# A change to a kernel

A Trainium2 kernel in raw Bass. Each change is traced through the code before it is run; then its result is given, and at the end why.

## The inputs

From the reference program:

~~~python
kernel_name = 'mk_seq_postln_d4_jaxref_r8_9b6edc'
~~~

The reference program's inputs, by name, type and shape:

~~~text
L0_attn_hidden_states: float32 [2, 512, 512]
L0_attn_w_qkv: float32 [768, 512]
L0_attn_b_qkv: float32 [768]
L0_attn_w_dense: float32 [512, 512]
L0_attn_b_dense: float32 [512]
L0_ffn_Wq: float32 [64, 512]
L0_ffn_Wr: float32 [48, 64]
L0_ffn_aux_keys: float32 [128, 64]
L0_ffn_aux_values: float32 [128, 512]
L0_ffn_Wvd: float32 [32, 512]
L0_ffn_Wvu: float32 [512, 32]
L0_ffn_Wu1: float32 [128, 512]
L0_ffn_bu1: float32 [128]
L0_ffn_Wu2: float32 [1, 128]
L0_ffn_bu2: float32 [1]
L0_ffn_gate_w1: float32 []
L0_ffn_gate_bias: float32 []
L0_ffn_log_rel: float32 [128]
L1_attn_Wq: float32 [4096, 512]
L1_attn_Wk: float32 [1024, 512]
L1_attn_Wv: float32 [1024, 512]
L1_attn_Wo: float32 [512, 4096]
L1_ffn_Wg: float32 [1376, 512]
L1_ffn_Wu: float32 [1376, 512]
L1_ffn_Wd: float32 [512, 1376]
L1_ffn_ag: float32 [1376]
L1_ffn_au: float32 [1376]
L1_ffn_ad: float32 [512]
L2_attn_Wq: float32 [512, 512]
L2_attn_bq: float32 [512]
L2_attn_Wk: float32 [512, 512]
L2_attn_bk: float32 [512]
L2_attn_Wv: float32 [512, 512]
L2_attn_bv: float32 [512]
L2_attn_Wo: float32 [512, 512]
L2_attn_bo: float32 [512]
L2_ffn_gate_w: float32 [8, 512]
L2_ffn_base_w: float32 [512, 512]
L2_ffn_base_b: float32 [512]
L2_ffn_lora_A: float32 [8, 16, 512]
L2_ffn_lora_B: float32 [8, 512, 16]
L3_attn_wq: float32 [512, 512]
L3_attn_wk: float32 [512, 128]
L3_attn_wv: float32 [512, 128]
L3_attn_wo: float32 [512, 512]
L3_ffn_w1q: float32 [1376, 128]
L3_ffn_a1: float32 [2, 512]
L3_ffn_b1: float32 [1376, 2]
L3_ffn_w3q: float32 [1376, 128]
L3_ffn_a3: float32 [2, 512]
L3_ffn_b3: float32 [1376, 2]
L3_ffn_w2q: float32 [512, 344]
L3_ffn_a2: float32 [2, 1376]
L3_ffn_b2: float32 [512, 2]
~~~

## The kernel

This version passes the check below. Parts that the changes do not touch are left out, as marked.

~~~python
from contextlib import ExitStack
import numpy as np
import concourse.bass as bass
from concourse import mybir
F32 = mybir.dt.float32
BF16 = mybir.dt.bfloat16
F32R = mybir.dt.float32r
U32 = mybir.dt.uint32
ALU = mybir.AluOpType
ACT = mybir.ActivationFunctionType
AX = mybir.AxisListType
P = 128
NB = 2
T = 512
# ... lines 15 to 20 left out
NH, HD = 32, 16
GROUPS = 8
SR = 6 * HD
MR = 3
# ... lines 25 to 32 left out
    def __init__(self, sem, name, per=0):
        self.sem, self.name, self.per, self.total = sem, name, per, 0
# ... lines 35 to 40 left out
class PerBatch:
    def __init__(self, both):
        self.both = both
    def __getitem__(self, key):
        return self.both[(key[0], Signal.batch) + key[1:]]
class Share:
    def __init__(self, whole, before):
        self.whole, self.sem, self.before = whole, whole.sem, before
    def at(self, n):
        return self.before + n
class Steps:
    def __init__(self, eng, sig):
        self.eng, self.sig, self.n = eng, sig, 0
    def done(self, ins):
        self.n += 1
        ins.then_inc(self.sig.sem, 1)
        return self.n
    def wait(self, n=None):
        self.eng.wait_ge(self.sig.sem, self.n if n is None else n)
# ... lines 60 to 62 left out
def build(nc, d, out):
    ctx = ExitStack()
    sigs = {}
    def sig(name, per=0):
        sigs[name] = Signal(ctx.enter_context(nc.semaphore(name)), name, per)
        return sigs[name]
    def sb(name, shape, dt=F32, where=None):
        return (where or ctx).enter_context(nc.sbuf_tensor(name, shape, dt))
    with ctx:
        PS = ctx.enter_context(nc.psum_tensor("PS", [P, 8, 512], F32))
# ... lines 73 to 83 left out
        S = sb("S", [P, 2, D])
# ... lines 85 to 94 left out
        XLs = ExitStack()
# ... lines 96 to 98 left out
        XLs.close()
        WC = sb("WC", [P, 4640])
        S_const = sig("const_loaded")
        S_w0, S_w0o, S_w2, S_w3 = sig("w0_loaded"), sig("w0o_loaded"), sig("w2_loaded"), sig("w3_loaded")
        S_f0, S_b2, S_f2, S_f3 = sig("f0_w_loaded"), sig("b2_loaded"), sig("f2_w_loaded"), sig("f3_w_loaded")
        S_x = [sig("x%d_loaded" % b) for b in range(NB)]
        S_xT = [sig("xT%d_loaded" % b) for b in range(NB)]
        S_bar = sig("stage_done")
        S_store = sig("x_stored")
        S_step = sig("vector_step")
# ... lines 109 to 114 left out
        start = sig("constants_ready")
# ... lines 116 to 126 left out
        s_tail = {k: sig("tail_" + k) for k in TAIL}
        class Tail(Stage):
# ... lines 129 to 145 left out
            def turn(self, pe, u, ps):
                pe.wait_ge(self.s_x.sem, self.s_x.at(u + 1))
                for c in range(NC):
                    x = pe.transpose(ps[:, c * P:(c + 1) * P], self.XB[:, u, c * P:(c + 1) * P], ident[:, :])
# ... lines 150 to 178 left out
                    st.link(dve.scalar_tensor_tensor(src, self.XB[:, t, :], self.times, y, ALU.mult, ALU.add))
                    if self.add_t is not None:
                        st.link(dve.tensor_tensor(src, src, self.add_t, ALU.add))
                else:
                    src = self.XB[:, t, :]
                st.link(dve.bn_stats(stat[:, t % 2, :], src))
                st.link(dve.bn_aggr(mv[:, t % 2, :], stat[:, t % 2, :]))
                dve.tensor_scalar(ve[:, t % 2, :], mv[:, t % 2, 1:2], EPS, None, ALU.add)\
                   .then_inc(self.s_v.sem, 1)
            def finish(self, dve, u):
                dve.wait_ge(self.s_r.sem, self.s_r.at(u + 1))
                src = S[:, u % 2, :] if self.y or self.y_done else self.XB[:, u, :]
                dve.tensor_scalar(self.XB[:, u, :], src, mv[:, u % 2, 0:1], rstd[:, u % 2, :],
                                  ALU.subtract, ALU.mult).then_inc(self.s_x.sem, 1)
            def vector(self, dve, st):
                for t in range(NT + 1):
                    if t < NT:
                        self.mean(dve, st, t, PS[:, self.y_bank(t), :] if self.y else
                                  PS[:, 4 + t, :] if self.y_done else None)
                    if t >= 1:
                        self.finish(dve, t - 1)
                dve.wait_ge(self.s_x.sem, self.s_x.at(NT))
            def root(self, pool, t):
                pool.wait_ge(self.s_v.sem, self.s_v.at(t + 1))
                self.slot_free(pool, t)
                pool.tensor_tensor(rstd[:, t % 2, :], ve[:, t % 2, :], halfneg[:, :], ALU.pow)\
                    .then_inc(self.s_r.sem, 1)
            def gpsimd(self, pool):
                for t in range(NT):
                    self.root(pool, t)
            def take(self, act, t, ps):
                act.wait_ge(self.s_tp.sem, self.s_tp.at(t + 1))
                act.copy(self.XT[:, :, t * P:(t + 1) * P], ps.rearrange("p (c q) -> p c q", c=NC))\
                   .then_inc(self.s_t.sem, 1)
            def scalar(self, act):
                for t in range(0 if self.last else NT):
                    self.take(act, t, PS[:, self.t_bank(t), :])
        L1 = ExitStack()
        XHa = sb("XHa", [P, NC, T], F32R, L1)
        A1H = sb("A1H", [P, NC, 256], F32R, L1)
        A1L = sb("A1L", [P, NC, 256], F32R, L1)
        B1H = sb("B1H", [P, NC, 384], F32R, L1)
        B1L = sb("B1L", [P, NC, 384], F32R, L1)
        TAB = sb("TAB", [P, 4, T], F32, L1)
        XHb = sb("XHb", [P, NC, T], F32R, L1)
        kT = sb("kT", [P, 2, T], F32, L1)
        V1 = sb("V1", [P, NT, P], F32, L1)
        qT = sb("qT", [P, 3, T], F32, L1)
        RA = sb("RA", [P, 2, T], F32, L1)
        RB = sb("RB", [P, 2, T], F32, L1)
        PR = sb("PR", [P, 2, SCOLS], F32, L1)
        PRT = sb("PRT", [P, 2, NT, T], F32, L1)
        OTH = sb("OTH", [P, GQ, T], F32R, L1)
        OTL = sb("OTL", [P, GQ, T], F32R, L1)
        NX = sb("NX", [P, 2, NT], F32, L1)
        SM = sb("SM", [P, 2, NT], F32, L1)
        RCP = sb("RCP", [P, 2, NT], F32, L1)
        Wo1H = sb("Wo1H", [P, GQ, D], F32R, L1)
        Wo1L = sb("Wo1L", [P, GQ, D], F32R, L1)
        L1.close()
        WA = sb("WA", [P, 8192])
        s_lv, s_lvd = sig("variance_ready"), sig("logvar_ready")
        def variances(dve, st, b):
            for t in range(NT):
                st.done(dve.bn_stats(VST[:, NT * b + t, :], XBB[:, b, t, :]))
            st.wait()
            for t in range(NT):
                dve.bn_aggr(VV[:, NT * b + t, :], VST[:, NT * b + t, :]).then_inc(s_lv.sem, 1)
        A16 = ExitStack()
        KQ = sb("KQ", [P, 48, T], BF16, A16)
        PB = sb("PB", [P, PBS, T], F32, A16)
        CTX = sb("CTX", [P, 2, NT, P], F32, A16)
        OT = sb("OT", [P, T], F32, A16)
        HI = sb("HI", [P, 3, T], BF16, A16)
        MID = sb("MID", [P, 3, T], BF16, A16)
        LOW = sb("LOW", [P, 3, T], BF16, A16)
        REST = sb("REST", [P, 2, T], F32, A16)
        NM = sb("NM", [P, 2, 16], F32, A16)
        NMR = sb("NMR", [P, 16], F32, A16)
        NM3 = sb("NM3", [P, 2, MR * 16], BF16, A16)
        NMT = sb("NMT", [MR * 16, 2, P], BF16, A16)
        RC = sb("RC", [P, NT, 4], F32, A16)
        A16.close()
        r16 = WB[:, 0:4096].rearrange("p (k n) -> p k n", n=T)
        rope_cos, rope_sin = r16[:, 0, :], r16[:, 1, :]
        ROT_A, ROT_B, ROT = r16[:, 2:4, :], r16[:, 4:6, :], r16[:, 6:8, :]
        V_few = WC[:, 2304:3520].rearrange("p (b t n) -> p b t n", b=NB, t=NT)
        V_all = WB[:, 0:4480].rearrange("p (b t n) -> p b t n", b=NB, t=NT)
        AUX = 6
        s16 = {k: sig("a16_" + k) for k in (
            "ones_loaded proj_psum v_psum v_ready pads_ready turned rotated hi_ready rest_ready mid_ready lo_ready "
            "rows0_loaded rows1_loaded rows2_loaded scores_ready max_ready max_step max_parts maxT_psum maxT_ready "
            "max0_loaded max1_loaded scoresT_ready exp_ready probs_ready pv_ready outT_ready out_psum ctx_ready "
            "ctxT_psum ctxT_ready biased").split()}
        class Attention16(Stage):
            def __init__(self, W, Wo, nkv, scale, loaded, cols=None, vbias=None, rope=False, bo=None,
                         bias_loaded=None):
                self.W, self.Wo, self.scale, self.loaded, self.bias_loaded = W, Wo, scale, loaded, bias_loaded
                self.nkv, self.rep, self.wide = nkv, NH // nkv, nkv == NH
                self.cols, self.vbias, self.rope, self.bo = cols, vbias, rope, bo
                self.slots = 24 if self.wide else 32
                self.VA = V_all if self.wide else V_few
                one = [(0, "k", 0), (0, "q", 0), (0, "k", 1), (0, "q", 1), (0, "k", 2), (0, "q", 2), (0, "k", 3),
                       (0, "q", 3)] if self.wide else [(0, "k", 0), (0, "q", 0), (0, "q", 1), (0, "q", 2), (0, "q", 3)]
                self.chunks = one + [(1, kind, i) for _, kind, i in one]
                self.each = len(one)
                self.banks = (0, 1, 2, 3, 4, 5, AUX, 7) if self.wide else (4, AUX, 2, 5, AUX)
                self.begun = 0 if rope else 4 if self.wide else 2
                self.late = {3: 8, 4: 9, 5: 10, 6: 11, 7: 12, 8: 13, 9: 14, 10: 15} if self.wide else \
                    {1: 5, 2: 6, 4: 7, 6: 8, 8: 9}
                self.lag = 1 if self.wide else 3 if rope else 2
                self.out_step = 11 if self.wide else 10
                M, V = len(self.chunks), NB * NT if self.wide else NB
                events = dict(
                    ones_loaded=16, proj_psum=M, v_psum=V, v_ready=V,
                    pads_ready=2, turned=M if rope else 0, rotated=M if rope else 0, hi_ready=M, rest_ready=M,
                    mid_ready=M, lo_ready=M, rows0_loaded=96 * len(range(0, M, 3)),
                    rows1_loaded=96 * len(range(1, M, 3)), rows2_loaded=96 * len(range(2, M, 3)),
                    scores_ready=96, max_ready=96, max_step=48, max_parts=16, maxT_psum=16, maxT_ready=16,
                    max0_loaded=128, max1_loaded=128, scoresT_ready=160, exp_ready=160, probs_ready=160, pv_ready=48,
                    outT_ready=16, out_psum=16, ctx_ready=16, ctxT_psum=8, ctxT_ready=8,
                    biased=NB * NT if bo is not None else 0)
                self.on = {k: s16[k].claim(n) for k, n in events.items()}
                self.on["taken"] = self.on["turned" if rope else "rest_ready"]
                self.tails = [Tail(b, self.y_tile, banks=True, biased=self.on["biased"] if bo is not None else None)
                              for b in range(NB)]
                self.b = 0
                self.aux = None
            def rows(self, m):
                share = self.on["rows%d_loaded" % (m % 3)]
                return share.sem, share.at(96 * (m // 3 + 1))
            def row_chunks(self, G):
                b, c = divmod(G // 2, NC)
                if self.wide:
                    return self.each * b + 2 * c, self.each * b + 2 * c + 1
                return self.each * b, self.each * b + 1 + c
            def query(self, G, h):
                return (G // 2 % 3 if self.wide else G // 2 % NC) * 8 + G % 2 * 4 + h
            def key(self, G, h):
                return 24 + self.query(G, h) if self.wide else 32 + G
            def bias(self, m, p=slice(0, P)):
                b, kind, i = self.chunks[m]
                n = i if kind == "q" else 4 + i
                return self.cols[p, n:n + 1]
            def bank(self, m):
                return self.banks[m] if m < self.each else AUX
            def project(self, pe, m, c):
                on = self.on
                b, kind, i = self.chunks[m]
                at = P * i + (D if kind == "k" else 0)
                if c == 0 and m >= 6 and self.bank(m) == AUX:
                    pe.wait_ge(*self.aux)
                if c == 0 and m < 8 and self.wide and m in (4, 5):
                    pe.wait_ge(on["v_ready"].sem, on["v_ready"].at(m - 3))
                if c == 0 and m == 7 and self.wide:
                    pe.wait_ge(on["v_ready"].sem, on["v_ready"].at(4))
                if c == 0 and m == 4 and not self.wide:
                    pe.wait_ge(on["taken"].sem, on["taken"].at(2))
                if c == 0 and m == 5 and not self.wide:
                    pe.wait_ge(*self.aux)
                    if self.rope:
                        pe.wait_ge(S_xT[b].sem, 16)
                x = pe.matmul(PS[:, self.bank(m), :], self.W[:, c, at:at + P], XTT[:, b, c, :],
                              start=(c == 0), stop=(c == NC - 1))
                if c == NC - 1:
                    x.then_inc(s16["proj_psum"].sem, 1)
                    if self.bank(m) == AUX:
                        self.aux = on["taken"].sem, on["taken"].at(m + 1)
            def project_v(self, pe, b, t, c):
                on, n = self.on, self.nkv * HD
                at = D + n
                bank = AUX if b else 4 + t if self.wide else 7
                if b and c == 0 and (self.wide or t == 0):
                    pe.wait_ge(*self.aux)
                ps = PS[:, bank, :] if self.wide else PS[:, bank, t * P:(t + 1) * P]
                x = pe.matmul(ps, XTT[:, b, c, t * P:(t + 1) * P], self.W[:, c, at:at + n],
                              start=(c == 0), stop=(c == NC - 1))
                if c == NC - 1 and (self.wide or t == NT - 1):
                    x.then_inc(s16["v_psum"].sem, 1)
                    if bank == AUX:
                        self.aux = on["v_ready"].sem, on["v_ready"].at(NT * b + t + 1 if self.wide else b + 1)
            def scores(self, pe, G, a):
                on, u = self.on, 6 * G + a
                b = 2 * (u % 2)
                if u >= 2:
                    pe.wait_ge(on["max_ready"].sem, on["max_ready"].at(u - 1))
                elif self.wide:
                    pe.wait_ge(on["taken"].sem, on["taken"].at(2 * u + 2))
                else:
                    pe.wait_ge(on["taken"].sem, on["taken"].at(u + 2))
                if a == 0 and G % 2 == 0:
                    k, q = self.row_chunks(G)
                    pe.wait_ge(*self.rows(k))
                    pe.wait_ge(*self.rows(q))
                if a == 3 and G >= 1:
                    pe.wait_ge(on["maxT_ready"].sem, on["maxT_ready"].at(G))
                i, first, last = PASS1[a]
                n = (i + 1) * P
                for j, h in enumerate(range(first, last)):
                    if i == 1:
                        ps = PS[:, b + j // 2, 256 * (j % 2):256 * (j % 2) + n]
                    elif i == 0:
                        ps = PS[:, b, P * j:P * j + n]
                    else:
                        ps = PS[:, b + j, 0:n]
                    pe.matmul(ps, KQ[0:SR, self.query(G, h), i * P:(i + 1) * P],
                              KQ[0:SR, self.key(G, h), 0:n], start=True, stop=False)
                    x = pe.matmul(ps[:, n - P:n], identb[:, :], mask_qk[:, :], start=False, stop=True)
                x.then_inc(s16["scores_ready"].sem, 1)
            def max_T(self, pe, G):
                on = self.on
                pe.wait_ge(on["max_parts"].sem, on["max_parts"].at(G + 1))
                pe.transpose(PS[0:MR * 16, 3, 0:P // 2].bitcast(BF16), NM3[:, G % 2, :], identb[:, :])\
                  .then_inc(s16["maxT_psum"].sem, 1)
            def scoresT(self, pe, s, k):
                on, n = self.on, 10 * s + k
                if n >= 2:
                    pe.wait_ge(on["exp_ready"].sem, on["exp_ready"].at(n - 1))
                elif self.wide:
                    pe.wait_ge(on["taken"].sem, on["taken"].at(n + 5))
                elif n == 0:
                    pe.wait_ge(on["taken"].sem, on["taken"].at(4))
                if k == 0:
                    share = on["max%d_loaded" % (s % 2)]
                    pe.wait_ge(share.sem, share.at(16 * (s // 2 + 1)))
                if n == 0:
                    pe.wait_ge(on["ones_loaded"].sem, on["ones_loaded"].at(16))
                ps = PS[:, 4 + n % 2, :]
                if k < 4:
                    blocks = [(k, 0, 0)]
                elif k < 8:
                    blocks = [(k - 4, 1, 0), (k - 4, 3, 384)]
                else:
                    blocks = [(2 * (k - 8), 2, 0), (2 * (k - 8) + 1, 2, 256)]
                for h, j, at in blocks:
                    x = pe.matmul(ps[:, at:at + T - j * P], KQ[0:SR + MR, self.key(s, h), j * P:(j + 1) * P],
                                  KQ[0:SR + MR, self.query(s, h), j * P:T], start=True, stop=True)
                x.then_inc(s16["scoresT_ready"].sem, 1)
            def pv(self, pe, G, part):
                on, b = self.on, G // GROUPS
                if part == 0 and G == 0:
                    pe.wait_ge(on["pads_ready"].sem, on["pads_ready"].at(2))
                    if self.wide:
                        pe.wait_ge(on["taken"].sem, on["taken"].at(8))
                elif part == 0:
                    pe.wait_ge(on["ctx_ready"].sem, on["ctx_ready"].at(G))
                    if G % 2 == 0:
                        pe.wait_ge(on["ctxT_ready"].sem, on["ctxT_ready"].at(G // 2))
                if part == 0 and G % GROUPS == 0:
                    pe.wait_ge(on["v_ready"].sem, on["v_ready"].at((b + 1) * (NT if self.wide else 1)))
                pe.wait_ge(on["probs_ready"].sem, on["probs_ready"].at(10 * G + (4, 8, 10)[part]))
                for j in ((0,), (1, 3), (2,))[part]:
                    for h in range(4):
                        v = (4 * G + h) % NH // self.rep * 17
                        k, at = ((h, 0), (4 + h, 0), (8 + h // 2, 256 * (h % 2)), (4 + h, 384))[j]
                        x = pe.matmul(PS[32 * h:32 * h + 32, 7, j * P:T], self.VA[:, b, j, v:v + 32],
                                      PB[:, (10 * G + k) % PBS, at:at + T - j * P],
                                      start=(j == 0), stop=(j == 2), tile_position=(0, 32 * h))
                x.then_inc(s16["pv_ready"].sem, 1)
            def back(self, pe, G):
                on = self.on
                pe.wait_ge(on["outT_ready"].sem, on["outT_ready"].at(G + 1))
                for t in range(NT):
                    x = pe.transpose(PS[:, 7, t * P:(t + 1) * P], OT[:, t * P:(t + 1) * P], ident[:, :])
                x.then_inc(s16["out_psum"].sem, 1)
            def ctx_T(self, pe, C, bank):
                on = self.on
                pe.wait_ge(on["ctx_ready"].sem, on["ctx_ready"].at(2 * C + 2))
                for t in range(NT):
                    x = pe.transpose(PS[:, bank, t * P:(t + 1) * P], CTX[:, C % 2, t, :], ident[:, :])
                x.then_inc(s16["ctxT_psum"].sem, 1)
            def out_part(self, pe, b, t, c, bank):
                on = self.on
                pe.wait_ge(on["ctxT_ready"].sem, on["ctxT_ready"].at(NC * b + c + 1))
                return pe.matmul(PS[:, bank, :], XTT[:, b, c, t * P:(t + 1) * P], self.Wo[:, c, :],
                                 start=(c == 0), stop=(c == NC - 1))
            def y_tile(self, pe, t, ps):
                return self.out_part(pe, 1, t, NC - 1, t)
            def aside(self, pe, s, k):
                if self.wide and s == 0:
                    if k < 4:
                        self.project(pe, 6, k)
                    elif 5 <= k < 9:
                        self.project(pe, 7, k - 5)
                first = 1 if self.wide else 6
                if s in self.late and first <= k < first + NC:
                    self.project(pe, self.late[s], k - first)
                if self.wide and s in (1, 2) and 1 <= k <= 8:
                    self.project_v(pe, 1, 2 * s - 2 + (k - 1) // 4, (k - 1) % 4)
                if not self.wide and s == 3 and k >= 6:
                    for c in range(NC):
                        self.project_v(pe, 1, k - 6, c)
                t = s - self.out_step
                if 0 <= t - 2 < NT and k == 5:
                    self.turn_first(pe, t - 2)
                if 0 <= t < NT and k >= 7:
                    for c in ((0,), (1,), (2, 3))[k - 7]:
                        if c == 0:
                            pe.wait_ge(*self.aux)
                        x = self.out_part(pe, 0, t, c, AUX)
                    if k == 9:
                        x.then_inc(self.tails[0].s_y.sem, 1)
                        self.aux = self.tails[0].s_v.sem, self.tails[0].s_v.at(t + 1)
            def turn_first(self, pe, t):
                pe.wait_ge(*self.aux)
                self.tails[0].turn(pe, t, PS[:, AUX, :])
                self.aux = self.tails[0].s_t.sem, self.tails[0].s_t.at(t + 1)
            def tensor(self, pe):
                on, last = self.on, NB * GROUPS
                self.loaded(pe)
                for m in range(self.begun, 4 if self.wide else 3):
                    for c in range(NC):
                        self.project(pe, m, c)
                if not self.wide:
                    for t in range(NT):
                        for c in range(NC):
                            self.project_v(pe, 0, t, c)
                    for c in range(NC):
                        self.project(pe, 3, c)
                for G in range(2):
# ... lines 499 to 551 left out
            def take(self, dve, m):
                on, ps = self.on, PS[:, self.bank(m), :]
# ... lines 554 to 560 left out
                elif self.cols is None:
                    x = dve.tensor_tensor(REST[:, m % 2, :], ps, HI[:, m % 3, :], ALU.subtract)
                else:
                    x = dve.scalar_tensor_tensor(REST[:, m % 2, :], ps, self.bias(m), HI[:, m % 3, :],
                                                 ALU.add, ALU.subtract)
                x.then_inc(s16["rest_ready"].sem, 1)
            def turn(self, dve, m):
                on, ps = self.on, PS[:, self.bank(m), :]
# ... lines 569 to 571 left out
                lo, hi = slice(0, 64), slice(64, P)
                dve.scalar_tensor_tensor(ROT_A[:, m % 2, :], ps, self.bias(m), rope_cos, ALU.add, ALU.mult)
                dve.scalar_tensor_tensor(ROT_B[lo, m % 2, :], ps[hi], self.bias(m, hi), rope_sin[hi],
                                         ALU.add, ALU.mult)
                dve.scalar_tensor_tensor(ROT_B[hi, m % 2, :], ps[lo], self.bias(m, lo), rope_sin[lo],
                                         ALU.add, ALU.mult).then_inc(s16["turned"].sem, 1)
            def take_v(self, dve, b, t):
# ... lines 579 to 581 left out
                bank = AUX if b else 4 + t if self.wide else 7
                if self.wide:
                    va = self.VA[:, b, t, 0:n].rearrange("p (h e) -> p h e", e=17)[:, :, 0:HD]
                    ps = PS[:, bank, :].rearrange("p (h e) -> p h e", e=HD)
                    x = dve.tensor_tensor(va, ps, self.vbias.rearrange("p (h e) -> p h e", e=HD), ALU.add)
                else:
                    va = self.VA[:, b, :, 0:n].rearrange("p t (h e) -> p t h e", e=17)[:, :, :, 0:HD]
                    ps = PS[:, bank, :].rearrange("p (t h e) -> p t h e", t=NT, e=HD)
                    if self.vbias is None:
                        x = dve.tensor_copy(va, ps)
                    else:
                        vb = self.vbias.rearrange("p (h e) -> p h e", e=HD).unsqueeze(1)
                        x = dve.tensor_tensor(va, ps, vb.to_broadcast([P, NT, self.nkv, HD]), ALU.add)
                x.then_inc(s16["v_ready"].sem, 1)
            def maxima(self, dve, G, a):
# ... lines 597 to 602 left out
                i, h, _ = PASS1[a]
# ... lines 604 to 699 left out
            def split_max(self, pool, G):
# ... lines 701 to 704 left out
                nm, n3 = NM[:, G % 2, :], NM3[:, G % 2, :].rearrange("p (r n) -> p r n", r=MR)
# ... lines 706 to 772 left out
            def high(self, act, m):
# ... lines 774 to 778 left out
                if m >= 3:
                    act.wait_ge(*self.rows(m - 3))
                if self.rope:
                    x = act.copy(HI[:, m % 3, :], ROT[:, m % 2, :])
                elif self.cols is None:
                    x = act.copy(HI[:, m % 3, :], PS[:, self.bank(m), :])
                else:
                    x = act.activation(HI[:, m % 3, :], PS[:, self.bank(m), :], ACT.Identity, bias=self.bias(m))
# ... lines 787 to 791 left out
            def take_max(self, act, G):
# ... lines 793 to 797 left out
                act.copy(NMT[:, G % 2, :], PS[0:MR * 16, 3, 0:P // 2].bitcast(BF16))\
# ... lines 799 to 807 left out
            def take_ctx(self, act, C, bank):
# ... lines 809 to 814 left out
                act.copy(XTT[:, b, c, :], PS[:, bank, :]).then_inc(s16["ctxT_ready"].sem, 1)
# ... lines 816 to 873 left out
            def load_max(self, sp, G):
                on = self.on
                sp.wait_ge(on["maxT_ready"].sem, on["maxT_ready"].at(G + 1))
                a = self.query(G, 0)
                sp.dma_start(KQ[SR:SR + MR, a:a + 4, :], NMT[:, G % 2, :])\
                  .then_inc(s16["max%d_loaded" % (G % 2)].sem, 16)
            def load_rows(self, sp, m):
# ... lines 881 to 883 left out
                a = self.query(G, 0) if kind == "q" else self.key(G, 0) if self.wide else 32 + 8 * b
# ... lines 885 to 890 left out
                rows = s16["rows%d_loaded" % (m % 3)]
                sp.wait_ge(on["mid_ready"].sem, on["mid_ready"].at(m + 1))
                for r in (4, 5) if kind == "q" else (1, 5):
                    sp.dma_start(KQ[r * HD:(r + 1) * HD, a:a + 8, :], MID[:, m % 3, :]).then_inc(rows.sem, 16)
                sp.wait_ge(on["lo_ready"].sem, on["lo_ready"].at(m + 1))
                r = 3 if kind == "q" else 0
                sp.dma_start(KQ[r * HD:(r + 1) * HD, a:a + 8, :], LOW[:, m % 3, :]).then_inc(rows.sem, 16)
            def high_rows(self, eng, m):
                on = self.on
                b, kind, i = self.chunks[m]
                a = self.query(2 * NC * b + 2 * i, 0) if kind == "q" else \
                    self.key(2 * NC * b + 2 * i, 0) if self.wide else 32 + 8 * b
                rows = s16["rows%d_loaded" % (m % 3)]
                eng.wait_ge(on["hi_ready"].sem, on["hi_ready"].at(m + 1))
                for r in (0, 1, 2) if kind == "q" else (2, 3, 4):
                    eng.dma_start(KQ[r * HD:(r + 1) * HD, a:a + 8, :], HI[:, m % 3, :]).then_inc(rows.sem, 16)
            def sync(self, sp, prefetch):
                on = self.on
                n = 24 if self.wide else 16
                ones = KQ[SR:SR + MR, self.slots:self.slots + n, :].bitcast(F32)
# ... lines 911 to 927 left out
        F0 = ExitStack()
# ... lines 929 to 941 left out
        F0.close()
        f0 = {k: sig("f0_" + k, n) for k, n in dict(
# ... lines 944 to 958 left out
        class Ffn0(Stage):
# ... lines 960 to 971 left out
            def tensor(self, pe):
                pe.wait_ge(S_f0.sem, 16)
                def mms(ps, pairs, s):
                    for i, (a, b) in enumerate(pairs):
                        x = pe.matmul(ps, a, b, start=(i == 0), stop=(i == len(pairs) - 1))
# ... lines 977 to 1135 left out
        s1 = {k: sig("l1_" + k) for k in (
            "a_loaded b_loaded wo_loaded a_hi a_lo b_hi b_lo wo_hi wo_lo proj read rope v_psum v_ready scores negmax "
            "exp recip norm pT_psum pT pv oT_hi oT y added").split()}
        s1_tab = sig("l1_tab_loaded")
        s1_xh, s1_xl = sig("l1_x_hi"), sig("l1_x_lo")
# ... lines 1141 to 1146 left out
        class Attention1(Stage):
# ... lines 1148 to 1180 left out
            def scores(self, pe, n, i):
# ... lines 1182 to 1188 left out
                ps = PS[:, 2 + i % 2, 0:w]
                pe.matmul(ps, qT[:, n % 3, w - P:w], kT[:, u % 2, 0:w], start=True, stop=False)
                pe.matmul(ps[:, w - P:w], identb[:, :], mask_qk[:, :], start=False, stop=True)\
# ... lines 1192 to 1230 left out
            def tensor(self, pe):
                for p in (0, 1):
                    for _ in self.project(pe, p):
                        pass
                self.project_v(pe, 0)
                for _ in self.project(pe, 2):
                    pass
                for n in range(GQ * NU):
# ... lines 1239 to 1246 left out
                    for _ in q:
# ... lines 1248 to 1252 left out
                    if h == 1 and u + 1 < NU:
                        for _ in self.project(pe, 5 * u + 5):
# ... lines 1255 to 1269 left out
            def rope(self, dve, p):
# ... lines 1271 to 1273 left out
                ps, slot, c = PS[:, p % 2, :], p % 2, 2 if p % 5 == 0 else 0
                dve.tensor_tensor(RA[:, slot, :], ps, TAB[:, c, :], ALU.mult)
                dve.tensor_tensor(RB[0:64, slot, :], ps[64:128], TAB[64:128, c + 1, :], ALU.mult)
                dve.tensor_tensor(RB[64:128, slot, :], ps[0:64], TAB[0:64, c + 1, :], ALU.mult)\
# ... lines 1278 to 1482 left out
        F1 = ExitStack()
# ... lines 1484 to 1492 left out
        F1.close()
        H1 = WB[:, 3072:4096].rearrange("p (s n) -> p s n", s=2)
        AD = WB[:, 4096:4608]
        f1 = {k: sig("f1_" + k) for k in (
# ... lines 1497 to 1510 left out
        class Ffn1(Stage):
# ... lines 1512 to 1515 left out
            def gate_up(self, pe, m):
# ... lines 1517 to 1521 left out
                for kind, (w, x) in enumerate(((high, XH2), (high, XL2), (low, XH2))):
                    if kind == 2:
                        pe.wait_ge(f1["w_lo"].sem, m + 1)
                    for bank, a in ((m % 2, 0), (2 + m % 2, 512)):
                        for c in range(NC):
# ... lines 1527 to 1530 left out
                            ins = pe.matmul(PS[:, bank, :], w[:, a + c * P:a + (c + 1) * P], x[b][c],
                                            start=(kind == 0 and c == 0), stop=(kind == 2 and c == NC - 1))
                ins.then_inc(f1["gu_psum"].sem, 1)
            def down(self, pe, m):
                high, low = WHs[m][:, 1024:1536], WLs[m][:, 1024:1536]
                pe.wait_ge(f1["h_lo"].sem, m + 1)
                for t in range(NT):
                    if m == M1:
                        pe.wait_ge(self.tails[0].s_t.sem, self.tails[0].s_t.at(t + 1))
                    rows = slice(t * P, (t + 1) * P)
                    for i, (h, w) in enumerate(((HH, high), (HL, high), (HH, low))):
                        x = pe.matmul(PS[:, 4 + t, :], h[:, m % 2, rows], w,
# ... lines 1543 to 1645 left out
            def sync(self, sp):
# ... lines 1647 to 1652 left out
                for m in range(RING, M):
                    sp.wait_ge(f1["w_lo"].sem, m - RING + 1)
                    self.load(sp, m)
                    if m in (15, 16, 17, 18):
                        at = slice((m - 15) * 2048, (m - 14) * 2048)
                        sp.wait_ge(f1["gu_psum"].sem, M1)
                        sp.dma_start(WA[:, at], d["w2"][:, at]).then_inc(S_w2.sem, 16)
        F2 = ExitStack()
# ... lines 1661 to 1668 left out
        F2.close()
        f2 = {k: sig("f2_" + k, n) for k, n in dict(
# ... lines 1671 to 1675 left out
        class Ffn2(Stage):
# ... lines 1677 to 1736 left out
            def vector(self, dve, st):
# ... lines 1738 to 1763 left out
                for b in range(NB):
                    rows = slice(b * NT, (b + 1) * NT)
                    dve.tensor_tensor(LO[:, b].rearrange("p t (e r) -> p t e r", e=8),
                                      self.low()[:, rows, 0:P].rearrange("p t (e r) -> p t e r", e=8),
                                      WF[:, 0, rows, :].unsqueeze(3).to_broadcast([P, NT, 8, 16]), ALU.mult)\
# ... lines 1769 to 1775 left out
        F3 = ExitStack()
# ... lines 1777 to 1787 left out
        F3.close()
        f3 = {k: sig("f3_" + k) for k in "xs z_psum z_hi z gu_psum silu h z2_psum z2 hs".split()}
        f3_b_hi, f3_b_lo = sig("f3_b_hi"), sig("f3_b_lo")
        f3_a2_loaded = sig("f3_a2_loaded")
# ... lines 1792 to 1795 left out
        class Ffn3(Stage):
# ... lines 1797 to 1811 left out
            def gate_up(self, pe, b, m):
# ... lines 1813 to 1815 left out
                cols = slice(m * P, (m + 1) * P)
# ... lines 1817 to 1820 left out
            def two_columns(self, pe, b):
# ... lines 1822 to 1825 left out
                for m in range(M3):
                    pe.wait_ge(f3["h"].sem, M3 * b + m + 1)
                    j = 32 * (m % 4)
                    x = pe.matmul(PS[j:j + 32, 6, :], A2[:, m, :], H3[:, m, :], start=(m < 4), stop=(m >= M3 - 4),
                                  tile_position=(0, j))
# ... lines 1831 to 1865 left out
            def narrow(self, dve, st, b):
# ... lines 1867 to 1872 left out
                low = slice(32, 64)
# ... lines 1874 to 1884 left out
            def vector(self, dve, st):
                self.narrow(dve, st, 0)
                low = slice(64, 96)
# ... lines 1888 to 1891 left out
                for b in range(NB):
                    for m in range(M3):
                        n = M3 * b + m
                        dve.wait_ge(f3["silu"].sem, n + 1)
                        if n == M3:
                            dve.wait_ge(f3["z2_psum"].sem, 1)
                        dve.tensor_tensor(H3[:, m, :], PS[:, 2 + m % 2, :], SG3[:, m % 2, :], ALU.mult)\
                           .then_inc(f3["h"].sem, 1)
                        if n == 2:
                            self.narrow(dve, st, 1)
                        if b and m in (2, 4, 6, 8):
                            t = m // 2 - 1
                            one.mean(dve, st, t, PS[:, 4 + t % 2, :])
                        if b and m in (4, 6, 8, 10):
                            one.finish(dve, m // 2 - 2)
                    self.sums(dve, st, b)
                for t in range(NT + 1):
                    if t < NT:
                        self.tails[1].mean(dve, st, t, PS[:, 4 + t % 2, :])
                    if t:
                        self.tails[1].finish(dve, t - 1)
                dve.wait_ge(self.tails[1].s_x.sem, self.tails[1].s_x.at(NT))
            def gpsimd(self, pool):
                low, up = slice(64, 96), slice(M3 * P, 2 * M3 * P)
                pool.wait_ge(f3_b_hi.sem, 2)
                pool.tensor_tensor(BP[low, up], f3_b[low, up], BP[low, up].bitcast(F32), ALU.subtract)\
                    .then_inc(f3_b_lo.sem, 1)
                for tail in self.tails:
                    tail.gpsimd(pool)
            def store(self, sp):
                for b, tail in enumerate(self.tails):
                    for t in range(NT):
                        sp.wait_ge(tail.s_x.sem, tail.s_x.at(t + 1))
                        sp.dma_start(out[b, :, t, :], XBB[:, b, t, :]).then_inc(S_store.sem, 16)
        consts += [(iota8[:, :], d["c_iota8"]), (bcols[:, :], d["c_bcols"]), (WB[:, 0:1024], d["c_rope0"])]
        W0 = WA[:, 0:3072].rearrange("p (c n) -> p c n", c=NC)
        Wo0 = WA[:, 3072:5120].rearrange("p (c n) -> p c n", c=NC)
        b0v = WA[:, 5120:5248]
        bo0 = WA[:, 5248:5760]
        W2 = WA[:, 0:6144].rearrange("p (c n) -> p c n", c=NC)
        Wo2 = WA[:, 6144:8192].rearrange("p (c n) -> p c n", c=NC)
        b2v = WC[:, 3616:4128]
        bo2 = WC[:, 4128:4640]
        W3 = WA[:, 0:3072].rearrange("p (c n) -> p c n", c=NC)
        Wo3 = WA[:, 3072:5120].rearrange("p (c n) -> p c n", c=NC)
        def load0(eng):
            eng.wait_ge(S_w0.sem, 16)
            eng.wait_ge(S_xT[0].sem, 16)
        def bias0(eng):
            eng.wait_ge(S_w0o.sem, 16 * 3)
        def load2(eng):
            eng.wait_ge(S_w2.sem, 16 * 4)
        def bias2(eng):
            eng.wait_ge(S_b2.sem, 16 * 2)
        def load3(eng):
            eng.wait_ge(S_w3.sem, 16 * 3)
        def prefetch0(sp, k):
            if k == 0:
                sp.dma_start(WC[:, 0:2293], d["f0_w"]).then_inc(S_f0.sem, 16)
                sp.wait_ge(a0.on["rest_ready"].sem, a0.on["rest_ready"].at(NB * 5))
                a1.first(sp)
        def prefetch2(sp, k):
            if k == 0:
                sp.dma_start(WC[:, 0:3616], d["f2_w"]).then_inc(S_f2.sem, 16)
                sp.wait_ge(a2.on["proj_psum"].sem, a2.on["proj_psum"].at(NB * 8))
                sp.wait_ge(a2.on["v_psum"].sem, a2.on["v_psum"].at(NB * NT))
            else:
                at = slice((0, 2048, 4096)[k - 1], (2048, 4096, 5120)[k - 1])
                sp.dma_start(WA[:, at], d["w3"][:, at]).then_inc(S_w3.sem, 16)
        def prefetch3(sp, k):
            at = slice(1248 * k, 1248 * (k + 1))
            sp.dma_start(WB[:, at], d["f3_w"][:, at]).then_inc(S_f3.sem, 16)
            if k == 3:
                sp.dma_start(f3_b, d["f3_b"]).then_inc(S_f3.sem, 16)
        a0 = Attention16(W0, Wo0, 8, 1.0 / 16, load0, bcols[:, 0:5], b0v, True, bo0, bias_loaded=bias0)
        f0s = [Ffn0()]
        a1 = Attention1()
        f1s = [Ffn1()]
        a2 = Attention16(W2, Wo2, 32, 0.25, load2, bcols[:, 5:13], b2v, False, bo2, bias_loaded=bias2)
        f2s = [Ffn2()]
        a3 = Attention16(W3, Wo3, 8, 0.25, load3)
        f3s = [Ffn3()]
        stages = [a0, *f0s, a1, *f1s, a2, *f2s, a3, *f3s]
        block = ctx.enter_context(nc.Block())
        @block.tensor
        def _(pe):
            pe.wait_ge(start.sem, START)
            pe.wait_ge(S_const.sem, 16 * len(consts))
            for k, stage in enumerate(stages):
                Signal.batch = stage.b
                stage.tensor(pe)
                pe.drain().then_inc(S_bar.sem, 1)
                pe.wait_ge(S_bar.sem, 4 * (k + 1))
        @block.scalar
        def _(act):
            act.wait_ge(start.sem, START)
            for k, stage in enumerate(stages):
                Signal.batch = stage.b
                stage.scalar(act)
                act.drain().then_inc(S_bar.sem, 1)
                act.wait_ge(S_bar.sem, 4 * (k + 1))
        @block.vector
        def _(dve):
            dve.memset(ones[:, :], 1.0).then_inc(start.sem, 1)
            dve.memset(halfneg[:, :], -0.5).then_inc(start.sem, 1)
            dve.wait_ge(S_const.sem, 16 * len(consts))
            dve.tensor_copy(ident_masks_b[:], ident_masks[:]).then_inc(start.sem, 1)
            dve.wait_ge(start.sem, START)
            st = Steps(dve, S_step)
            for k, stage in enumerate(stages):
                Signal.batch = stage.b
                stage.vector(dve, st)
                dve.drain().then_inc(S_bar.sem, 1)
                dve.wait_ge(S_bar.sem, 4 * (k + 1))
        @block.gpsimd
        def _(pool):
            pool.wait_ge(start.sem, START)
            for k, stage in enumerate(stages):
                Signal.batch = stage.b
                stage.gpsimd(pool)
                pool.drain().then_inc(S_bar.sem, 1)
                pool.wait_ge(S_bar.sem, 4 * (k + 1))
        @block.sync
        def _(sp):
            def until(stage):
                sp.wait_ge(S_bar.sem, 4 * (stages.index(stage) + 1))
            sp.dma_start(XTT[:, 0], d["xT"][0]).then_inc(S_xT[0].sem, 16)
            sp.dma_start(WA[:, 0:3072], d["w0qkv"]).then_inc(S_w0.sem, 16)
            for buf, src in consts:
                sp.dma_start(buf, src).then_inc(S_const.sem, 16)
            sp.dma_start(WA[:, 5120:5248], d["b0v"].partition_broadcast(P)).then_inc(S_w0o.sem, 16)
            sp.dma_start(WA[:, 5248:5760], d["b0o"].partition_broadcast(P)).then_inc(S_w0o.sem, 16)
            sp.dma_start(WA[:, 3072:5120], d["w0o"]).then_inc(S_w0o.sem, 16)
            sp.dma_start(XTT[:, 1], d["xT"][1]).then_inc(S_xT[1].sem, 16)
            for b in range(NB):
                sp.dma_start(XBB[:, b], d["x"][b]).then_inc(S_x[b].sem, 16)
            Signal.batch = 0
            a0.sync(sp, prefetch0)
            until(a0)
            sp.dma_start(TAB[:, :, :], d["c_rope1"]).then_inc(s1_tab.sem, 16)
            a1.sync(sp)
            sp.wait_ge(s1["v_psum"].sem, NU)
            sp.wait_ge(s1["a_lo"].sem, NG)
            f1s[0].load(sp, 0)
            sp.wait_ge(s1["b_lo"].sem, NG)
            f1s[0].load(sp, 1)
            until(a1)
            f1s[0].sync(sp)
            until(f1s[0])
            a2.sync(sp, prefetch2)
            until(f2s[-1])
            a3.sync(sp, prefetch3)
            until(a3)
            sp.dma_start(B2[:, :], d["f3_b2"]).then_inc(f3_a2_loaded.sem, 16)
            sp.dma_start(A2[:, :, :], d["f3_a2"]).then_inc(f3_a2_loaded.sem, 16)
            f3s[0].store(sp)
            sp.wait_ge(S_store.sem, 16 * NB * NT)
def chunked(w):
    k = w.shape[0] // P
    return np.ascontiguousarray(w.reshape(k, P, -1).transpose(1, 0, 2))
def heads(w, n, width):
    return w.reshape(n, width, *w.shape[1:])
def tables():
    f = np.float32
    c = {}
    eye = np.eye(P, dtype=f)
    q, k = np.arange(P)[:, None], np.arange(P)[None, :]
    m = np.where(k > q, f(MASKED), f(0))
    c["c_ident_masks"] = np.stack([eye, m, m.T], 1)
    c["c_iota8"] = np.tile(np.arange(8, dtype=f), (P, 1))
    pos = np.arange(T, dtype=f)
    inv = (1.0 / 1000000.0 ** (np.arange(0, HD, 2, dtype=f) / f(HD))).astype(f)
    fr = np.outer(pos, inv).astype(f)
    cos, sin = np.cos(fr), np.sin(fr)
    rows = lambda a, b: np.repeat(np.concatenate([a, b], 1).T, 8, axis=0)
    c["c_rope0"] = np.concatenate([rows(cos, cos), rows(sin, -sin)], 1).astype(f)
    c["c_ones"] = np.full((MR, 24 * T // 2), 0x3F803F80, np.uint32).view(f)
    inv = (1.0 / 500000.0 ** (np.arange(0, L1D, 2, dtype=f) / L1D)).astype(f)
    wl = 2.0 * np.pi / inv
    scaled = np.where(wl > 1024 / 1.0, inv / 8.0, inv)
    smooth = (1024 / wl - 1.0) / (4.0 - 1.0)
    smoothed = (1.0 - smooth) / 8.0 * inv + smooth * inv
    medium = (wl <= 1024 / 1.0) & (wl >= 1024 / 4.0)
    inv = np.where(medium, smoothed, scaled).astype(f)
    fr = (pos[:, None] * inv[None, :]).astype(f).T
    cos, sin = np.cos(fr).astype(np.float64), np.sin(fr).astype(np.float64)
    both = np.concatenate([cos, cos], 0)
# ... lines 2079 to 2082 left out
def layout(i):
# ... lines 2084 to 2127 left out
    def rows(w):
        return np.concatenate([w, np.zeros((pad,) + w.shape[1:], f)])
    gu = [rows(i[n]).reshape(M1, P, NC, P).transpose(0, 3, 2, 1).reshape(M1, P, 512)
          for n in ("L1_ffn_Wg", "L1_ffn_Wu")]
    dn = rows(np.ascontiguousarray(i["L1_ffn_Wd"].T)).reshape(M1, P, D)
    a["f1_w"] = np.ascontiguousarray(np.concatenate(gu + [dn], 2))
    a["f1_agu"] = np.ascontiguousarray(np.stack([rows(i["L1_ffn_ag"]).reshape(M1, P).T,
                                                 rows(i["L1_ffn_au"]).reshape(M1, P).T], 1))
# ... lines 2136 to 2180 left out
~~~

## The check

Each version is built for the chip and then run in the instruction-level simulator with its race detector on. The run must end, and the outputs must be finite and agree with the reference within bounds. A version can fail by a data race, a semaphore race, a deadlock, NaN or inf, wrong values, a read of memory that it has not written, or a refusal by the build. The simulator fills memory that was never written with NaN and refuses most reads of bytes that still belong to an earlier tile.

## Change 1, to the kernel above

~~~diff
--- before.py
+++ after.py
@@ -411,8 +411,10 @@
                 else:
                     blocks = [(2 * (k - 8), 2, 0), (2 * (k - 8) + 1, 2, 256)]
                 for h, j, at in blocks:
-                    x = pe.matmul(ps[:, at:at + T - j * P], KQ[0:SR + MR, self.key(s, h), j * P:(j + 1) * P],
-                                  KQ[0:SR + MR, self.query(s, h), j * P:T], start=True, stop=True)
+                    pe.matmul(ps[:, at:at + T - j * P], KQ[0:64, self.key(s, h), j * P:(j + 1) * P],
+                              KQ[0:64, self.query(s, h), j * P:T], start=True, stop=False, tile_position=(0, 0))
+                    x = pe.matmul(ps[:, at:at + T - j * P], KQ[64:SR + MR, self.key(s, h), j * P:(j + 1) * P],
+                              KQ[64:SR + MR, self.query(s, h), j * P:T], start=False, stop=True, tile_position=(64, 0))
                 x.then_inc(s16["scoresT_ready"].sem, 1)
             def pv(self, pe, G, part):
                 on, b = self.on, G // GROUPS
~~~

### Trace

1. The diff has one hunk, in `Attention16.scoresT`. The single matmul over `KQ[0:SR + MR, ...]` (start and stop both true) becomes two. The first covers partitions 0:64 with `start=True, stop=False, tile_position=(0, 0)`. The second covers 64:99 with `start=False, stop=True, tile_position=(64, 0)`. Both write `ps[:, at:at + T - j * P]` of `PS[:, 4 + n % 2, :]`, which is bank 4 or 5. `then_inc` on `scoresT_ready` stays on the last `x`. No wait, buffer or total changes.

2. Shapes. `HD` is 16, so `SR = 6 * HD` = 96, and with `MR = 3` the contraction is 99 rows. The parts are 64 and 35 rows, with no row dropped or doubled. Both operands of the second matmul start at partition 64, matching row position 64, and 64 + 35 = 99 fits within the tile 64..127. The output starts at partition 0, matching column position 0, with M = 128. The Trainium skill page on TensorE asks for positions at 0/32/64/96 that match the operands' start partitions, and this holds. For k = 0, j = 0 there are 512 output columns, one whole bank. Nothing printed makes the operands illegal.

3. Do the new reads come after their writes? For k = 0 the code waits `share.at(16 * (s // 2 + 1))` on `max%d_loaded`, covering rows 96:99 of the query. For n = 0 it waits on `ones_loaded`, covering the same rows of the key. Rows 0:96 are covered by the `rows(k)` and `rows(q)` waits in `scores`, on the same queue. The two new reads together touch exactly the old bytes, so these waits still cover them.

4. Does the accumulation keep the right values? Trip n = 0 (s = 0, k = 0): `start=True` on bank 4 clears its bits and overwrites columns 0:512, then the second adds to the same columns. Trip k = 4: blocks are `(0, 1, 0)` and `(0, 3, 384)`. The first pair opens and finishes columns 0:384; the second pair's start clears the bank's bits but not its data, then fills 384:512. No finished group needs its bits again. Last trip n = 159 (s = 15, k = 9): blocks `(2, 2, 0)` and `(3, 2, 256)`, bank 5, following the same pattern. In issue order the sums are right.

5. Does the count of `scoresT_ready` hold? Each call increments once after the loop, giving 160 in all, equal to `scoresT_ready=160`. The last issued matmul carries it, and the page on TensorE states that matmuls complete in program order, across tiles as well. That order covers completion, not exclusion of overlap in time.

6. Can the two matmuls of a pair write one bank together? The first occupies array rows 0..63, the second rows 64..127. These are different row groups, and the Trainium skill says that matmuls in distinct row groups run concurrently, with starts about 4 ns apart. Between them the code has no wait and no semaphore: the first has no `then_inc`. Both stream up to 512 columns into bank 4, all four quadrants, so their streams overlap nearly entirely.

7. Is that overlap allowed? The Trainium skill's PSUM page says different row tiles cannot access the same bank at the same time and that software must synchronise them. Two TensorE writes from different row tiles of one tiling mode into one bank × quadrant were measured to raise `PSUM_COLLISION` at four or more columns. Here the narrowest block is 128 columns. The conflict is therefore met at the very first pair, n = 0, and again between consecutive blocks at k = 4, where the earlier row-64 tile and the next row-0 tile share the bank.

8. Do the neighbouring tiled matmuls excuse this? `pv` uses `tile_position=(0, 32 * h)` on `PS[32 * h:32 * h + 32, 7, ...]`. Those are column tiles on disjoint partitions of a bank, which the same page allows. `two_columns` likewise uses `(0, j)`. Neither puts two row tiles into one bank, so nothing in the printed code resembles the new pair.

9. Weighing: shapes, reads, sums and counts close. What remains is the unordered pair of row tiles writing one bank in every `scoresT` call of all three `Attention16` stages. The forecast is a data race, a PSUM bank conflict between the two matmuls, at the first pair of stage `a0`. The chief uncertainty is whether the detector treats two matmuls on one queue as ordered.

Verdict before the run: it fails with a data race (chance of passing: 24 in 100).

### Result

The version failed with a data race.

~~~text
PsumBankConflict: PSUM bank conflict (core 0): PE WRITE(PS) and the earlier PE WRITE(PS) both use PSUM bank 4, partitions 0-31, and nothing orders them: the earlier instruction is PE instruction #102 and engine PE is only synchronized with PE instructions through #89. PSUM collision: two Tensor Engine matmuls from different row tiles (stationary operands at SBUF partitions 0 and 64, tiling mode 64x128) write the same PSUM bank quadrant (partitions 0-127 and 0-127) without ordering. The PE array runs different row tiles of one tiling mode concurrently; on trn2 this is NRT error 1004 (PSUM_COLLISION) at 4 or more fp32 columns per matmul and silently wrong sums at 1-2 columns.
Prior Instruction I-177 :  PE Matmult wait:S[a16_ones_loaded]>=16 out=[dt.float32@PS_set+2048:[[4096, 128], [1, 512]]] in=[dt.bfloat16@KQ_set:[[24576, 64], [1, 512]], dt.bfloat16@KQ_set+16384:[[24576, 64], [1, 128]]] start_tensor_calc=True stop_tensor_calc=False tile_size=(64, 128) tile_position=(0, 0) 
Current Instruction I-178 :  PE Matmult out=[dt.float32@PS_set+2048:[[4096, 128], [1, 512]]] in=[dt.bfloat16@KQ_set+1572864:[[24576, 35], [1, 512]], dt.bfloat16@KQ_set+1589248:[[24576, 35], [1, 128]]] start_tensor_calc=False stop_tensor_calc=True tile_size=(64, 128) tile_position=(64, 0)  update:S[a16_scoresT_ready]++1
~~~

## Trying a fix

Steps 6 and 7 found it: instructions I-177 and I-178, row tiles 0 and 64, both write bank 4, and PE is synchronized only through #89, not #102. The repair must order each pair, and also the consecutive blocks that step 7 names for `k == 4`.

~~~diff
--- before.py
+++ after.py
@@ -270,5 +270,5 @@
             "rows0_loaded rows1_loaded rows2_loaded scores_ready max_ready max_step max_parts maxT_psum maxT_ready "
             "max0_loaded max1_loaded scoresT_ready exp_ready probs_ready pv_ready outT_ready out_psum ctx_ready "
-            "ctxT_psum ctxT_ready biased").split()}
+            "ctxT_psum ctxT_ready biased half_ready").split()}
         class Attention16(Stage):
             def __init__(self, W, Wo, nkv, scale, loaded, cols=None, vbias=None, rope=False, bo=None,
@@ -298,5 +298,5 @@
                     max0_loaded=128, max1_loaded=128, scoresT_ready=160, exp_ready=160, probs_ready=160, pv_ready=48,
                     outT_ready=16, out_psum=16, ctx_ready=16, ctxT_psum=8, ctxT_ready=8,
-                    biased=NB * NT if bo is not None else 0)
+                    biased=NB * NT if bo is not None else 0, half_ready=352)
                 self.on = {k: s16[k].claim(n) for k, n in events.items()}
                 self.on["taken"] = self.on["turned" if rope else "rest_ready"]
@@ -304,4 +304,5 @@
                               for b in range(NB)]
                 self.b = 0
+                self.halves = 0
                 self.aux = None
             def rows(self, m):
@@ -411,7 +412,14 @@
                 else:
                     blocks = [(2 * (k - 8), 2, 0), (2 * (k - 8) + 1, 2, 256)]
-                for h, j, at in blocks:
-                    pe.matmul(ps[:, at:at + T - j * P], KQ[0:64, self.key(s, h), j * P:(j + 1) * P],
-                              KQ[0:64, self.query(s, h), j * P:T], start=True, stop=False, tile_position=(0, 0))
+                def ordered(ins):
+                    self.halves += 1
+                    ins.then_inc(s16["half_ready"].sem, 1)
+                    pe.wait_ge(on["half_ready"].sem, on["half_ready"].at(self.halves))
+                for i, (h, j, at) in enumerate(blocks):
+                    if i:
+                        ordered(x)
+                    ordered(pe.matmul(ps[:, at:at + T - j * P], KQ[0:64, self.key(s, h), j * P:(j + 1) * P],
+                                      KQ[0:64, self.query(s, h), j * P:T], start=True, stop=False,
+                                      tile_position=(0, 0)))
                     x = pe.matmul(ps[:, at:at + T - j * P], KQ[64:SR + MR, self.key(s, h), j * P:(j + 1) * P],
                               KQ[64:SR + MR, self.query(s, h), j * P:T], start=False, stop=True, tile_position=(64, 0))
~~~

Each row-0 half completes before its row-64 half starts, and a nonfinal block before the next. Per `s` that is 16 first halves plus 6 nonfinal second halves, 22, so 16 values of `s` give 352. Across calls, `exp_ready` orders reuse of a bank. The last matmul keeps its single increment. The new semaphore and the left-out body of `claim` carry some risk, which looks small. Chance of passing: 88 in 100.

The patched version passed the check.

The run confirms that the waits on `half_ready` close the reported conflict; the patched version was not run on a chip. The patch cures the fault and keeps the split. It gives up the overlap of the two row tiles, and holds later PE work behind each wait. The forecast's 22 per `s` and 352 per stage recount correctly. The order between consecutive blocks was not tested alone, so its need rests on the rule.

## Why change 1 failed

The deciding rule is on the Trainium skill's PSUM page: different row tiles must not access one bank at the same time, and software must keep them apart. Accumulation by `start=False` gives no such order. Before the change, each block was one 99-row matmul at row position 0, so no second row tile wrote the bank. A chip would be harmed too: the page reports error 1004 measured at 4 or more columns (this kernel on a chip: not run).

The trace in hindsight. The forecast was right, and by the reported cause: step 7 decided it, on the row-tile rule, after step 6 found nothing between the pair. Both steps hold. Step 2's legality of the 35-row tile is borne out, since the patched version keeps that tile and passed. The further conflict between blocks at k = 4 in step 7 was never reported: the failing run stopped earlier, and the patched version orders those blocks as well. Step 8's `pv` comparison agrees with the PSUM page on column tiles.

To carry over. When one matmul is split along its contraction into tiles of one tiling mode at different row positions, check that the tiles write different PSUM banks or that a wait or an explicit drain orders them; issue order on the TensorE queue is not enough for two row tiles of one tiling mode in one bank and quadrant.
